# A change to a kernel

A Trainium2 kernel in raw Bass. Each change is traced through the code before it is run; then its result is given, and at the end why.

## The inputs

The reference program's inputs, by name, type and shape:

~~~text
x: float32 [3125, 128]
src: int32 [103125]
dst: int32 [103125]
edge_attr_32: float32 [103125, 32]
edge_weight: float32 [103125]
L0_gnn_W: float32 [32, 128]
L0_gnn_b: float32 [32]
L0_gnn_att_src: float32 [4, 32]
L0_gnn_att_dst: float32 [4, 32]
L2_gnn_w_in: float32 [128, 64]
L2_gnn_b_in: float32 [64]
L2_gnn_w_f1: float32 [32, 64]
L2_gnn_b_f1: float32 [64]
L2_gnn_w_f2: float32 [64, 64]
L2_gnn_b_f2: float32 [64]
L2_gnn_w_o1: float32 [64, 128]
L2_gnn_b_o1: float32 [128]
L2_gnn_w_o2: float32 [128, 128]
L2_gnn_b_o2: float32 [128]
L3_gnn_WQ: float32 [128, 128]
L3_gnn_bQ: float32 [128]
L3_gnn_WK: float32 [128, 128]
L3_gnn_bK: float32 [128]
L3_gnn_WV: float32 [128, 128]
L3_gnn_bV: float32 [128]
L3_gnn_WO: float32 [128, 128]
L3_gnn_bO: float32 [128]
L3_gnn_W1: float32 [128, 128]
L3_gnn_b1: float32 [128]
L3_gnn_W2: float32 [128, 128]
L3_gnn_b2: float32 [128]
L3_gnn_ln1_g: float32 [128]
L3_gnn_ln1_b: float32 [128]
L3_gnn_ln2_g: float32 [128]
L3_gnn_ln2_b: float32 [128]
~~~

## The kernel

This version passes the check below. Parts that the changes do not touch are left out, as marked.

~~~python
from contextlib import ExitStack
import math
import concourse.bass as bass
from concourse import mybir
F32 = mybir.dt.float32
BF16 = mybir.dt.bfloat16
F16 = mybir.dt.float16
I16 = mybir.dt.int16
I32 = mybir.dt.int32
U32 = mybir.dt.uint32
ALU = mybir.AluOpType
ACT = mybir.ActivationFunctionType
# ... lines 13 to 18 stand in the diff
D = 128
E = 103125
NCH = 7
CH = 448
NP = NCH * CH
HALF = NP // 2
NB = 112
NBLK = NP // NB
BPC = CH // NB
TILES = -(-E // P)
LASTE = E - (TILES - 1) * P
G = 13
BODY = 2 * G
ITERS = TILES // BODY
IB = -(-TILES // P)
H0 = 4
O0 = 32
R = 32
F2 = 64
NH = 8
HD = D // NH
SUB = 4
SUBS = [(k, min(SUB, G - k)) for k in range(0, G, SUB)]
# ... lines 42 to 47 left out
WIN = 64
BPSUM = 512
FAR = 10000.0
CREDIT = BODY
# ... lines 52 to 73 left out
def build(nc, t, out):
    ctx = ExitStack()
    with ctx:
        def sb(name, shape, dt):
            return ctx.enter_context(nc.sbuf_tensor(name, shape, dt))
        def sem(name):
            return ctx.enter_context(nc.semaphore(name))
        tab_a = nc.dram_tensor("tab_a", (NP, 2 * H0), F32).ap()
# ... lines 82 to 84 left out
        tab_q = nc.dram_tensor("tab_q", (NP, D), F32).ap()
        win_d = nc.dram_tensor("win_d", (IB * P, 2), I16).ap()
        tab_kv = nc.dram_tensor("tab_kv", (NP, 2 * D), F32).ap()
        acc = ctx.enter_context(nc.psum_tensor("acc", [P, NCH, 512], F32))
        small = ctx.enter_context(nc.psum_tensor("small", [P, 512], F32))
        def nodes(ap):
# ... lines 91 to 93 left out
        va = sb("va", [P, NP], F32)
# ... lines 95 to 99 left out
        dst_key = sb("dst_key", [P, TILES], F16)
# ... lines 101 to 104 left out
        ed = sb("ed", [P, TILES * H0], F32)
        e4 = ed[:, :]
        ga = sb("ga", [P, 2, G, 2 * D], F32)
        gb = sb("gb", [P, 2, G, D], F32)
        msg = sb("msg", [P, G * D], F32)
        res = sb("res", [P, G * D], F32)
        parts = sb("parts", [P, 2, 3, G * D], BF16)
        sc = sb("sc", [P, G, NH], F32)
# ... lines 113 to 122 left out
        win_off = sb("win_off", [1, 2 * TILES], I16)
        covered = sb("covered", [1, 1], I32)
# ... lines 125 to 129 left out
        onehot = sb("onehot", [P, 2, NP], BF16)
        alpha = sb("alpha", [P, G * H0], F32)
        ex = sb("ex", [P, G, NH], F32)
        exv = sb("exv", [P, G, NH], F32)
        zacc = sb("zacc", [P, G, NH], F32)
# ... lines 135 to 148 stand in the diff
        sel = sb("sel", [3 * H0, H0], F32)
        headm = sb("headm", [P, NH], F32)
        colred = sb("colred", [P, 4], F32)
        zsum = sb("zsum", [P, NH], F32)
        zall = sb("zall", [P, NH], F32)
        zrec = sb("zrec", [P, NH], F32)
# ... lines 155 to 168 left out
        at = 0
        for name, width in (("L0_gnn_b", O0), ("L2_gnn_b_in", F2), ("L2_gnn_b_f2", F2),
                            ("L3_gnn_bQ", D), ("L3_gnn_bK", D), ("L3_gnn_bV", D)):
# ... lines 172 to 180 left out
        node_step = sem("node_step")
        loaded = sem("loaded")
        idx_loaded = sem("idx_loaded")
        pads_set = sem("pads_set")
        tab_done = sem("tab_done")
        out_done = sem("out_done")
        const_step = sem("const_step")
        const_v = sem("const_v")
        cov_ready = sem("cov_ready")
        win_step = sem("win_step")
        win_dma = sem("win_dma")
        z_part = sem("z_part")
        z_ready = sem("z_ready")
        attr_in = [sem("attr_in0"), sem("attr_in1")]
        attr_used = sem("attr_used")
        flt_T = sem("flt_T")
        flt_Tc = sem("flt_Tc")
        flt_h = sem("flt_h")
        flt_abs = sem("flt_abs")
        flt_exp = sem("flt_exp")
        flt_ln = sem("flt_ln")
        flt_hid = sem("flt_hid")
        flt_W = sem("flt_W")
        flt_m = sem("flt_m")
        def heads(ap):
            return ap.rearrange("p (t h) -> p t h", h=H0)
        e4h, lkh = heads(e4), heads(lk)
        def e4h_at(tile):
            return heads(ed[:, bass.ds(tile * H0, G * H0)])
        def exp_group(b):
            return parts[:, b, 0, 0:G * 3 * H0].rearrange("p (k h) -> p k h", k=G)
        def msg_wide(b):
# ... lines 213 to 215 left out
        def res_of(m):
            f = m.shape[2]
            return res[:, 0:G * f].rearrange("p (k f) -> p k f", f=f)
        def parts_wide(b):
            return [parts[:, b, s, :].rearrange("p (k f) -> p k f", f=D) for s in range(3)]
        def parts_narrow(b):
# ... lines 222 to 244 stand in the diff
        LASTQ = NBLK // NCH - 1
        def begin(eng, name):
            if AT[name] > 1:
                eng.wait_ge(node_step, AT[name] - 1)
        def dram_tab(table):
            return table.rearrange("(b p) f -> p b f", p=NB)
# ... lines 251 to 264 left out
        def _(sp):
            sp.wait_ge(pads_set, 2)
            for dst_ap, src_ap in loads:
                sp.dma_start(dst_ap, src_ap).then_inc(loaded, 16)
            whole = (IB - 1) * P
            last = TILES - 1 - whole
            for name, staged, after, pads in (("dst", stage_i, None, 2), ("src", stage_i, "dst_f", 3),
                                              ("edge_weight", stage_f, "src_copy", 4)):
                if after:
                    sp.wait_ge(node_step, AT[after])
                    sp.wait_ge(pads_set, pads)
# ... lines 276 to 280 left out
                sp.dma_start(staged[last:last + 1, IB - 1, 0:LASTE],
                             v[(whole + last) * P:E].rearrange("(r e) -> r e", r=1)).then_inc(idx_loaded, 16)
            sp.wait_ge(win_step, WIN_OFFS)
            sp.dma_start(win_d.rearrange("(b r) w -> r b w", r=P), win_st[:, :, :]).then_inc(win_dma, 16)
            sp.wait_ge(win_dma, 16)
            sp.dma_start(win_off[:, :], win_d[0:TILES, :].rearrange("(o t) w -> o (t w)", o=1)).then_inc(win_dma, 16)
# ... lines 287 to 293 stand in the diff
            begin(sp, "passE")
            av = t["edge_attr_32"]
            def attributes(b, first, edges):
                if b == 0:
                    sp.dma_start(gb[:, b, :, 0:R], av[bass.ds(first, G * P), :].rearrange("(k e) f -> e k f", e=P))\
# ... lines 299 to 307 left out
            with sp.Fori(1, ITERS - 1) as i:
                for b in range(2):
                    sp.wait_ge(attr_used, i * 2 + (b - 1))
                    attributes(b, i * (BODY * P) + b * G * P, P)
            for b in range(2):
                sp.wait_ge(attr_used, (ITERS - 1) * 2 + b - 1)
# ... lines 314 to 317 left out
            sp.wait_ge(node_step, AT[f"fin_cp{LASTQ}"])
            sp.dma_start(out[0:FULL * NB, :].rearrange("(b p) f -> p b f", p=NB), tabs[:, 0:FULL, :])\
                .then_inc(out_done, 16)
            sp.dma_start(out[FULL * NB:N, :], tabs[0:REST, FULL, :]).then_inc(out_done, 16)
            sp.wait_ge(out_done, 32)
        @block.gpsimd
        def _(pool):
            count = [0]
            def link(ins):
                count[0] += 1
                ins.then_inc(const_step, 1)
# ... lines 329 to 341 left out
            nc.gpsimd.iota(iota_i, pattern=[[1, NP]], base=-HALF, channel_multiplier=0).then_inc(node_step, 1)
            def gather(q, tables):
                pool.sem_inc(q.taken, 2)
                with pool.Fori(0, ITERS) as i:
                    for b in range(2):
                        pool.wait_ge(q.taken, i * 2 + (b + 1))
                        pool.nop(nofuse=True)
                        for table, idx, staged, buf, width in tables:
                            nc.gpsimd.tensor_copy(staged[:, b, :], idx[:, bass.ds(i * BODY + b * G, G)])\
                                .then_inc(q.idx_staged, 1)
                        pool.wait_ge(q.idx_staged, (i * 2 + (b + 1)) * len(tables))
                        pool.nop(nofuse=True)
                        for k in range(G):
                            for table, idx, staged, buf, width in tables:
                                nc.gpsimd.indirect_dma_start(
                                    buf[:, b, k, 0:width], None, table[:, :],
                                    bass.IndirectOffsetOnAxis(ap=staged[:, b, k:k + 1].bitcast(U32), axis=0))\
                                    .then_inc(q.gathered[b], 16)
            begin(pool, "win_flag")
            nc.gpsimd.partition_all_reduce(colred[:, 1:2], colred[:, 0:1], P, RMAX).then_inc(node_step, 1)
# ... lines 362 to 368 stand in the diff
            gather(pC, [(tab_w, *by_src, ga, O0 + H0)])
            pool.wait_ge(tab_done, 48)
            gather(pD, [(tab_h, *by_src, ga, D)])
# ... lines 372 to 378 stand in the diff
        def _(act):
            def stage(name, *args, **kw):
                begin(act, name)
                nc.scalar.activation(*args, **kw).then_inc(node_step, 1)
            def layernorm(n):
                stage(f"{n}_square", vb[:, :], va[:, :], ACT.Square)
                stage(f"{n}_std", nodes(vb[:, :]), acc[:, :, 0:CH], ACT.Sqrt, bias=eps_col[:, 0:1])
            def table(n, width, done):
                for r in range(LASTQ + 1):
                    begin(act, f"{n}_cp{r}")
                    if r == 0:
# ... lines 390 to 395 stand in the diff
                act.wait_ge(q.msg, g1)
                act.wait_ge(q.oh_used, i * BODY + (b * G + CREDIT - G))
                nc.scalar.activation(first, source(b), ACT.Copy).then_inc(q.part1, 1)
                act.wait_ge(q.rest1, g1)
                nc.scalar.activation(second, res_of(source(b)), ACT.Copy).then_inc(q.part2, 1)
            layernorm("ln0")
# ... lines 402 to 407 stand in the diff
            stage("exp_b2", exp_parts[:, :, H0:2 * H0], lkh, ACT.Copy)
            begin(act, "passB")
            with act.Fori(0, ITERS) as i:
                for b in range(2):
                    act.wait_ge(pB.oh_used, i * BODY + (b * G + CREDIT - G))
                    act.nop(nofuse=True)
                    nc.scalar.activation(exp_group(b), exp_parts[:, bass.ds(i * BODY + b * G, G), :], ACT.Copy)\
                        .then_inc(pB.part3, 1)
# ... lines 416 to 423 left out
            with act.Fori(0, ITERS) as i:
                for b in range(2):
                    act.wait_ge(pD.gathered[b], pD.have_rows(i))
                    act.wait_ge(pD.oh_used, i * BODY + (b * G + CREDIT - G))
                    nc.scalar.activation(parts_wide(b)[0], ga[:, b, :, 0:D], ACT.Copy).then_inc(pD.part1, 1)
                    act.wait_ge(pD.rest1, i * 2 + (b + 1))
                    nc.scalar.activation(parts_wide(b)[1], res_of(msg_wide(b)), ACT.Copy).then_inc(pD.part2, 1)
# ... lines 431 to 433 left out
            with act.Fori(0, ITERS) as i:
                for b in range(2):
                    for s, (k0, k) in enumerate(SUBS):
                        n1 = i * (2 * NSUB) + (b * NSUB + s + 1)
                        act.wait_ge(flt_T, n1)
                        nc.scalar.activation(attrT[:, 0:k * P], small[0:R, 0:k * P], ACT.Copy).then_inc(flt_Tc, 1)
# ... lines 440 to 458 left out
            table("tq", D, 4)
            table("tk", D, 5)
            table("tv", D, 6)
            begin(act, "passF")
# ... lines 463 to 471 stand in the diff
            table("fin", D, 7)
        @block.vector
        def _(dve):
            def step(ins):
                ins.then_inc(node_step, 1)
            def split(q, i, b, source, widths, credit=0):
                g1 = i * 2 + (b + 1)
                first, second, third = widths(b)
                dve.wait_ge(q.part1, g1)
                nc.vector.tensor_tensor(res_of(source(b)), source(b), first, ALU.subtract).then_inc(q.rest1, 1)
                dve.wait_ge(q.part2, g1)
                nc.vector.tensor_tensor(third, res_of(source(b)), second, ALU.subtract).then_inc(q.part3, 1)
                dve.wait_ge(q.part3, g1)
            def onehots(q, i, b, key):
                for k in range(G):
                    onehot_tile(q, i, b * G + k, key)
            def onehot_tile(q, i, n, key):
                dve.wait_ge(q.oh_used, i * BODY + (n - 1 + CREDIT))
                nc.vector.tensor_scalar(onehot[:, n % 2, :], iota_h[:, :], key[:, bass.ds(i * BODY + n, 1)], None,
                                        ALU.is_equal).then_inc(q.oh_ready, 1)
            def both_ways(run):
                dve.wait_ge(cov_ready, 1)
                with dve.If(dve.value_load(covered[0:1, 0:1], min_val=0, max_val=1)):
                    run(onehots_win)
                with dve.Else():
                    run(lambda q, i, b: onehots(q, i, b, dst_key))
            def onehots_win(q, i, b):
                dve.wait_ge(q.oh_used, i * BODY + (b * G + CREDIT - G))
                for w, key in enumerate((key_a, key_b)):
                    ins = nc.vector.tensor_tensor(
                        onehot_win(b, w), iota_w[:, :].unsqueeze(1).broadcast_to([P, G, WIN]),
                        key[:, bass.ds(i * BODY + b * G, G)].unsqueeze(2).broadcast_to([P, G, WIN]), ALU.is_equal)
                ins.then_inc(q.oh_ready, 1)
# ... lines 505 to 515 left out
            def windows():
                n = [0]
                def link(ins):
                    n[0] += 1
                    ins.then_inc(win_step, 1)
                    dve.wait_ge(win_step, n[0])
                first, last, ca, cb, lim, base_a, base_b, off = (wtmp[:, j, :] for j in range(8))
                ka, kb = (v[:, 0:EC].rearrange("p (b e) -> p b e", e=P) for v in (va, vb))
                def each(x):
                    return x.unsqueeze(2).broadcast_to([P, IB, P])
                begin(dve, "win")
                link(nc.vector.tensor_scalar(ka, stage_f[:, :, :], 0.0, 2.0 * NP, ALU.is_lt, ALU.mult))
                link(nc.vector.tensor_tensor(ka, ka, stage_f[:, :, :], ALU.add))
                link(nc.vector.tensor_reduce(first, ka, AXX, ALU.min))
                link(nc.vector.tensor_reduce(last, stage_f[:, :, :], AXX, ALU.max))
                for node, chunk in ((first, ca), (last, cb)):
                    link(nc.vector.tensor_scalar(chunk, node, float(CH), None, ALU.is_ge))
                    for c in range(2, NCH):
                        link(nc.vector.scalar_tensor_tensor(out=chunk, in0=node, scalar=float(c * CH), in1=chunk,
                                                            op0=ALU.is_ge, op1=ALU.add))
                link(nc.vector.tensor_scalar(lim, ca, float(CH), float(CH - WIN), ALU.mult, ALU.add))
                link(nc.vector.tensor_tensor(base_a, first, lim, ALU.min))
                link(nc.vector.tensor_scalar(lim, cb, float(CH), None, ALU.mult))
                link(nc.vector.scalar_tensor_tensor(out=base_b, in0=last, scalar=1.0 - WIN, in1=lim,
                                                    op0=ALU.add, op1=ALU.max))
                for w, (chunk, base) in enumerate(((ca, base_a), (cb, base_b))):
                    link(nc.vector.scalar_tensor_tensor(out=off, in0=chunk, scalar=float(BPSUM - CH), in1=base,
                                                        op0=ALU.mult, op1=ALU.add))
                    link(nc.vector.tensor_copy(win_st[:, :, w], off))
                assert n[0] == WIN_OFFS
                link(nc.vector.tensor_tensor(ka, stage_f[:, :, :], each(base_a), ALU.subtract))
                link(nc.vector.tensor_scalar(kb, ka, float(WIN), FAR, ALU.is_lt, ALU.mult))
                link(nc.vector.tensor_tensor(kb, kb, stage_f[:, :, :], ALU.add))
                link(nc.vector.tensor_tensor(kb, kb, each(base_b), ALU.subtract))
                link(nc.vector.tensor_reduce(first, kb, AXX, ALU.min))
                link(nc.vector.tensor_reduce(colred[:, 0:1], first, AXX, ALU.min))
                step(nc.vector.tensor_scalar(colred[:, 0:1], colred[:, 0:1], -1.0, None, ALU.mult))
                for half, key in (("ka", key_a), ("kb", key_b)):
                    begin(dve, f"{half}_copy")
                    step(nc.vector.tensor_copy(key[:, :].rearrange("p (b e) -> p b e", e=P), acc[:, 0:IB, 0:P]))
                nc.vector.tensor_scalar(covered[:, :], colred[0:1, 1:2], 0.0, None, ALU.is_le).then_inc(cov_ready, 1)
# ... lines 557 to 559 left out
            nc.vector.memset(ones_bf[:, :], 1.0)
            nc.vector.memset(ones_row[:, :], 1.0)
            nc.vector.memset(zero_bf[:, :], 0.0)
            nc.vector.memset(gb[:, :, :, :], 0.0)
            nc.vector.memset(eps_col[:, :], EPS).then_inc(const_v, 1)
# ... lines 565 to 570 stand in the diff
            for name, array, pads, n_in in (("dst", dstf, 0.0, 1), ("src", srcf, 0.0, 2), ("w", ew[:, :], None, 3)):
                begin(dve, f"{name}_f")
                dve.wait_ge(idx_loaded, 48 * n_in)
                if name == "w":
# ... lines 575 to 590 left out
            nc.vector.tensor_copy(src_idx[:, :], srcf[:, 0:TILES])
            step(nc.vector.tensor_scalar(padneg[:, :], dstf[:, TILES - 1:TILES], 0.0, -BIG, ALU.is_lt, ALU.mult))
            begin(dve, "wT_copy")
            nc.vector.tensor_copy(attT[:, :], small[0:O0, 0:2 * H0])
# ... lines 595 to 609 stand in the diff
            step(nc.vector.scalar_tensor_tensor(out=e4, in0=e4, scalar=0.2, in1=e4, op0=ALU.mult, op1=ALU.max))
            begin(dve, "logit_max")
            step(nc.vector.tensor_reduce(colred[:, 0:1], e4, AXX, ALU.max))
            begin(dve, "logit_neg")
            step(nc.vector.tensor_scalar(colred[:, 2:3], colred[:, 1:2], -1.0, None, ALU.mult))
# ... lines 615 to 628 left out
            def edges_C(targets):
                with dve.Fori(0, ITERS) as i:
                    for b in range(2):
                        g1 = i * 2 + (b + 1)
                        dve.wait_ge(pC.gathered[b], pC.have_rows(i))
                        dve.nop(nofuse=True)
                        nc.vector.tensor_tensor(alpha[:, :].rearrange("p (k h) -> p k h", h=H0), e4h_at(i * BODY + b * G),
                                                ga[:, b, :, O0:O0 + H0], ALU.mult).then_inc(pC.weight, 1)
                        dve.wait_ge(pC.weight, g1)
                        dve.nop(nofuse=True)
                        nc.vector.tensor_tensor(
# ... lines 640 to 642 left out
                            ALU.mult).then_inc(pC.msg, 1)
                        dve.wait_ge(pC.msg, g1)
                        dve.sem_inc(pC.taken, 1)
# ... lines 646 to 652 left out
            def edges_D(targets):
                with dve.Fori(0, ITERS) as i:
                    for b in range(2):
                        g1 = i * 2 + (b + 1)
# ... lines 657 to 676 left out
            def filter_messages(i, b, s):
                n1 = i * (2 * NSUB) + (b * NSUB + s + 1)
                k0, kn = SUBS[s]
                dve.wait_ge(flt_ln, n1)
                nc.vector.scalar_tensor_tensor(out=hid[:, 0:kn * P], in0=hid_r[:, 0:kn * P], scalar=-LOG2,
                                               in1=hid_e[:, 0:kn * P], op0=ALU.add, op1=ALU.add).then_inc(flt_hid, 1)
                if s == 0:
                    dve.wait_ge(pE.gathered[b], pE.have_rows(i))
                dve.wait_ge(flt_W, n1)
                dve.nop(nofuse=True)
                for j in range(kn):
                    k = k0 + j
                    ins = nc.vector.scalar_tensor_tensor(
# ... lines 690 to 692 left out
                ins.then_inc(flt_m, 1)
            def messages_done(i, b):
                dve.wait_ge(flt_m, i * (2 * NSUB) + ((b + 1) * NSUB + 1))
                dve.sem_inc(pE.msg, 1)
                dve.sem_inc(pE.taken, 1)
# ... lines 698 to 717 left out
            step(nc.vector.scalar_tensor_tensor(out=nodes(xT[:, :]), in0=acc[:, :, 0:CH], scalar=col("L2_gnn_b_o2"),
                                                in1=nodes(xT[:, :]), op0=ALU.add, op1=ALU.add))
            layernorm("ln3", xT[:, :], True)
            begin(dve, "passF")
            def edges_F(targets):
# ... lines 723 to 755 stand in the diff
            step(nc.vector.tensor_reduce(zsum[:, :], zacc[:, :, :].rearrange("p k h -> p h k"), AXX, ALU.add))
            begin(dve, "z_recip")
            step(nc.vector.reciprocal(zrec[:, :], zall[:, :]))
            begin(dve, "z_head")
            step(nc.vector.tensor_tensor(zhm[:, :], headm[:, :], zrec[:, :], ALU.mult))
# ... lines 761 to 779 left out
        def _(pe):
            mm = nc.tensor.matmul
            acc_row = acc[:, :, :].rearrange("p c n -> p (c n)")
            def dense(name, w, x):
                begin(pe, name)
                for c in range(NCH):
                    ins = mm(acc[0:w.shape[1], c, 0:CH], w, x[:, c * CH:(c + 1) * CH], start=True, stop=True)
                ins.then_inc(node_step, 1)
# ... lines 788 to 790 left out
            def table(n, x, w, bias=None):
                for r in range(LASTQ + 1):
                    begin(pe, f"{n}_mm{r}")
                    for j in range(NCH):
                        xb = x[:, (r * NCH + j) * NB:(r * NCH + j + 1) * NB]
                        if w is None:
                            ins = nc.tensor.transpose(acc[0:NB, j, 0:D], xb, ident[:, :])
# ... lines 798 to 801 left out
                        ins = mm(o, xb, w, start=bias is None, stop=True)
                    ins.then_inc(node_step, 1)
# ... lines 804 to 806 left out
            def close_acc(rows_out):
                for c in range(NCH):
                    ins = mm(acc[0:rows_out, c, 0:CH], zero_bf[:, 0:rows_out], zero_bf[:, :], start=False, stop=True)
                ins.then_inc(node_step, 1)
            def scatter_tile(q, stationaries, i, b, k):
                n = b * G + k
                pe.wait_ge(q.oh_ready, i * BODY + (n + 1))
                for st in stationaries(b, k):
                    for c in range(NCH):
# ... lines 816 to 857 stand in the diff
            def narrow(b, k):
                return [parts[:, b, 0, k * D:(k + 1) * D], parts[:, b, 1, k * F2:(k + 1) * F2]]
            begin(pe, "x_T")
            pe.wait_ge(loaded, LOADED)
            for blk in range(NBLK):
                j = blk % BPC
                ins = nc.tensor.transpose(acc[:, blk // BPC, j * NB:(j + 1) * NB], tabs[:, blk, :], ident[0:NB, 0:NB])
            ins.then_inc(node_step, 1)
            for name, staged in (("dst_T", stage_f), ("ka_T", va), ("kb_T", vb), ("src_T", stage_f), ("w_T", stage_f)):
# ... lines 867 to 869 left out
                for j in range(IB):
                    ins = nc.tensor.transpose(acc[:, j, 0:P], staged[:, j, :], ident[:, :])
                ins.then_inc(node_step, 1)
            begin(pe, "wT_T")
            nc.tensor.transpose(small[0:O0, 0:2 * H0], att[:, :], ident[0:2 * H0, 0:2 * H0])
            nc.tensor.transpose(small[:, 64:64 + O0], w0[:, :], ident[0:O0, 0:O0]).then_inc(node_step, 1)
            layernorm("ln0", xT)
# ... lines 877 to 893 stand in the diff
                n1 = i * (2 * NSUB) + (b * NSUB + s + 1)
                k0, kn = SUBS[s]
                if s == 0:
                    pe.wait_ge(attr_in[b], (i + 1) * (16 * (b + 1)))
                pe.wait_ge(flt_m, n1)
                for j in range(kn):
                    ins = nc.tensor.transpose(small[0:R, j * P:(j + 1) * P], gb[:, b, k0 + j, 0:R], ident[:, :])
                ins.then_inc(flt_T, 1)
            def attr_hidden(i, b, s):
# ... lines 903 to 905 left out
                if s == NSUB - 1:
                    pe.sem_inc(attr_used, 1)
                mm(small[0:F2, 0:kn * P], w_f1[:, :], attrT[:, 0:kn * P], start=True, stop=True).then_inc(flt_h, 1)
            def attr_filter(i, b, s):
# ... lines 910 to 912 left out
                for j in range(kn):
                    o = small[:, j * F2:(j + 1) * F2]
                    mm(o, ones_row[0:1, :], ROW["L2_gnn_b_f2"], start=True, stop=False)
                    ins = mm(o, hid[:, j * P:(j + 1) * P], w_f2[:, :], start=False, stop=True)
                ins.then_inc(flt_W, 1)
            def edges_E(i, last):
                for b in range(2):
                    ahead = None if last and b == 1 else (i + b, 1 - b)
                    pe.wait_ge(pE.part3, i * 2 + (b + 1))
# ... lines 922 to 926 left out
            pe.sem_inc(flt_m, 1)
            pe.sem_inc(pE.oh_used, CREDIT)
# ... lines 929 to 934 left out
            edges_E(ITERS - 1, True)
            close_acc(P)
            dense("o1_mm", w_o1[:, :], va)
            dense("o2_mm", w_o2[:, :], va)
# ... lines 939 to 945 stand in the diff
            dense("w2_mm", wsq[:, 5, :], va)
            layernorm("ln5", hT)
            table("fin", xT, None)
# ... lines 949 to 968 left out
~~~

## The check

Each version is built for the chip and then run in the instruction-level simulator with its race detector on. The run must end, and the outputs must be finite and agree with the reference within bounds. A version can fail by a data race, a semaphore race, a deadlock, NaN or inf, wrong values, a read of memory that it has not written, or a refusal by the build. The simulator fills memory that was never written with NaN and refuses most reads of bytes that still belong to an earlier tile. The race detector takes semaphore waits and drains, with what follows from them, as order. Queue order serves between TensorE's matmuls and transposes, except in the row-tile case below; on another engine it does not order a compute instruction's write after an earlier compute instruction's read, whatever the distance. It also counts as data races, when nothing orders them, two engines on one PSUM bank and 32-partition quadrant, reads included; two matmuls from different row tiles of one tiling mode into one bank and quadrant; and two Pool instructions in which different Q7 cores both read or both write the same 16 partitions, the cores being counted from each operand's start partition. A wait on an engine's compute instruction covers its earlier compute instructions. Most reads of SBUF or PSUM bytes last written under another tensor's name are refused, padding included.

## Change 1, to the kernel above

~~~diff
--- before.py
+++ after.py
@@ -13,6 +13,7 @@
 RMAX = bass.bass_isa.ReduceOp.max
 RADD = bass.bass_isa.ReduceOp.add
 AXX = mybir.AxisListType.X
+SP_ENGINE = mybir.EngineType.SP
 PE_ENGINE = mybir.EngineType.PE
 P = 128
 N = 3125
@@ -135,14 +136,21 @@
         attrT, hid, hid_r, hid_e = (vb[0:rows_, n * SUB * P:(n + 1) * SUB * P]
                                     for n, rows_ in enumerate((R, F2, F2, F2)))
         oh_flat = onehot[:, :, :].rearrange("p a n -> p (a n)")
+        def onehot_wins(b):
+            return oh_flat[:, b * G * 2 * WIN:(b + 1) * G * 2 * WIN].rearrange("p (k w n) -> p k w n", w=2, n=WIN)
         def onehot_win(b, w):
-            at = (b * 2 + w) * G * WIN
-            return oh_flat[:, at:at + G * WIN].rearrange("p (k n) -> p k n", n=WIN)
+            return onehot_wins(b)[:, :, w, :]
+        ohT = va[:, 0:G * P]
+        win_rows = gb
+        WB = G // 2 + 1
+        def small_bf():
+            return small[:, :].bitcast(BF16)
         iota_i = vb[:, :].bitcast(I32)
         iota_h = sb("iota_h", [P, NP], F16)
         ident = sb("ident", [P, P], F32)
         avg = sb("avg", [P, P], F32)
         ones_bf = sb("ones_bf", [P, P], BF16)
+        ident_bf = sb("ident_bf", [P, P], BF16)
         ones_row = sb("ones_row", [1, P], F32)
         zero_bf = sb("zero_bf", [P, CH], BF16)
         eps_col = sb("eps_col", [P, 1], F32)
@@ -222,23 +230,38 @@
             both = parts[:, b, 0, :].rearrange("p (k f) -> p k f", f=D)
             return [both[:, :, 0:F2], both[:, :, F2:D], parts[:, b, 1, 0:G * F2].rearrange("p (k f) -> p k f", f=F2)]
         class Pass:
-            def __init__(self, q, gathers):
-                self.gathers = gathers
-                self.idx_staged = sem(f"idx_staged_{q}")
-                self.gathered = [sem(f"gathered0_{q}"), sem(f"gathered1_{q}")]
-                self.taken = sem(f"taken_{q}")
-                self.msg = sem(f"msg_{q}")
-                self.part1 = sem(f"part1_{q}")
-                self.rest1 = sem(f"rest1_{q}")
-                self.part2 = sem(f"part2_{q}")
-                self.part3 = sem(f"part3_{q}")
+            def __init__(self, q, gathers, parts=True, local=False, scores=0):
                 self.oh_ready = sem(f"oh_ready_{q}")
                 self.oh_used = sem(f"oh_used_{q}")
-                self.score = [sem(f"score{n}_{q}") for n in range(4)]
-                self.weight = sem(f"weight_{q}")
+                self.gathers = gathers
+                if gathers:
+                    self.idx_staged = sem(f"idx_staged_{q}")
+                    self.gathered = [sem(f"gathered0_{q}"), sem(f"gathered1_{q}")]
+                    self.taken = sem(f"taken_{q}")
+                self.part3 = sem(f"part3_{q}")
+                if parts:
+                    self.msg = sem(f"msg_{q}")
+                    self.part1 = sem(f"part1_{q}")
+                    self.rest1 = sem(f"rest1_{q}")
+                    self.part2 = sem(f"part2_{q}")
+                if scores:
+                    self.score = [sem(f"score{n}_{q}") for n in range(scores)]
+                    self.weight = sem(f"weight_{q}")
+                if local:
+                    self.rows_in = [sem(f"rows_in0_{q}"), sem(f"rows_in1_{q}")]
+                    self.rows_used = sem(f"rows_used_{q}")
+                    self.turned = sem(f"turned_{q}")
+                    self.turned_sb = sem(f"turned_sb_{q}")
+                    self.local = sem(f"local_{q}")
             def have_rows(self, i):
                 return (i + 1) * (16 * G * self.gathers)
-        pA, pB, pC, pD, pE, pF = (Pass(q, n) for q, n in zip("ABCDEF", (2, 0, 1, 1, 1, 2)))
+        pA = Pass("A", 1, parts=False, local=True)
+        pB = Pass("B", 0, parts=False)
+        pC = Pass("C", 1, scores=1)
+        pD = Pass("D", 1)
+        pE = Pass("E", 1)
+        pA_all = Pass("A_all", 2, parts=False)
+        pF_all = Pass("F_all", 2, scores=4)
         block = ctx.enter_context(nc.Block())
         FULL = N // NB
         REST = N - FULL * NB
@@ -287,7 +310,27 @@
             def store(table, width, stage, c0=0):
                 sp.wait_ge(node_step, AT[stage])
                 sp.dma_start(dram_tab(table)[:, :, c0:c0 + width], tabs[:, :, 0:width]).then_inc(tab_done, 16)
+            def window_rows(q, table, c0, width, into):
+                with sp.Fori(0, ITERS) as i:
+                    for b in range(2):
+                        sp.wait_ge(q.rows_used, i * 2 + (b + 1))
+                        _, offs = nc.values_load_multi_w_load_instructions(
+                            win_off[0:1, bass.ds((i * BODY + b * G) * 2, 2 * G)], engines=[SP_ENGINE],
+                            min_val=0, max_val=NCH * BPSUM - WIN,
+                            skip_runtime_bounds_check_because="windows() keeps them in the tile's chunk")
+                        for k in range(G):
+                            for w in range(2):
+                                off = offs[2 * k + w]
+                                row = nc.s_assert_within(
+                                    off - (off // BPSUM) * (BPSUM - CH), 0, NP - WIN,
+                                    skip_runtime_bounds_check_because="windows() keeps them among the nodes")
+                                sp.dma_start(win_rows[w * WIN:(w + 1) * WIN, b, k, into:into + width],
+                                             table[bass.ds(row, WIN), c0:c0 + width]).then_inc(q.rows_in[b], 16)
             store(tab_a, 2 * H0, f"ta_cp{LASTQ}")
+            sp.wait_ge(cov_ready, 1)
+            sp.wait_ge(tab_done, 16)
+            with sp.If(sp.value_load(covered[0:1, 0:1], min_val=0, max_val=1)):
+                window_rows(pA, tab_a, H0, H0, 0)
             store(tab_w, O0 + H0, "den_recip")
             store(tab_h, D, f"th_cp{LASTQ}")
             store(tab_2, F2, f"t2_cp{LASTQ}")
@@ -362,7 +405,11 @@
             by_src, by_dst = (src_idx, idx_a), (dst_idx, idx_b)
             pool.wait_ge(tab_done, 16)
             pool.wait_ge(node_step, AT["keys"])
-            gather(pA, [(tab_a, *by_src, ga, 2 * H0), (tab_a, *by_dst, gb, 2 * H0)])
+            pool.wait_ge(cov_ready, 1)
+            with pool.If(pool.value_load(covered[0:1, 0:1], min_val=0, max_val=1)):
+                gather(pA, [(tab_a, *by_src, ga, 2 * H0)])
+            with pool.Else():
+                gather(pA_all, [(tab_a, *by_src, ga, 2 * H0), (tab_a, *by_dst, gb, 2 * H0)])
             begin(pool, "logit_all")
             nc.gpsimd.partition_all_reduce(colred[:, 1:2], colred[:, 0:1], P, RMAX).then_inc(node_step, 1)
             pool.wait_ge(tab_done, 32)
@@ -372,7 +419,7 @@
             pool.wait_ge(tab_done, 64)
             gather(pE, [(tab_2, *by_dst, ga, F2)])
             pool.wait_ge(tab_done, 16 * 7)
-            gather(pF, [(tab_kv, *by_src, ga, 2 * D), (tab_q, *by_dst, gb, D)])
+            gather(pF_all, [(tab_kv, *by_src, ga, 2 * D), (tab_q, *by_dst, gb, D)])
             begin(pool, "z_all")
             nc.gpsimd.partition_all_reduce(zall[:, :], zsum[:, :], P, RADD).then_inc(node_step, 1)
         @block.scalar
@@ -390,6 +437,12 @@
                         act.wait_ge(tab_done, 16 * done)
                     nc.scalar.activation(tabs[:, r * NCH:(r + 1) * NCH, 0:width], acc[0:NB, :, 0:width], ACT.Copy)\
                         .then_inc(node_step, 1)
+            def turn_copy(q, i, b, s):
+                k0, k1 = (0, WB) if s == 0 else (WB, G)
+                act.wait_ge(q.turned, i * 4 + (b * 2 + s + 1))
+                act.wait_ge(q.rows_used, i * 2 + (b + 2))
+                nc.scalar.activation(ohT[:, k0 * P:k1 * P], small_bf()[:, 0:(k1 - k0) * P], ACT.Copy)\
+                    .then_inc(q.turned_sb, 1)
             def split(q, i, b, source, widths):
                 g1 = i * 2 + (b + 1)
                 first, second = widths(b)[0:2]
@@ -402,6 +455,13 @@
             stage("whT_cp", nodes(va[0:O0, :]), acc[0:O0, :, 0:CH], ACT.Identity, bias=col("L0_gnn_b"))
             table("ta", 2 * H0, 0)
             table("tw", O0, 1)
+            begin(act, "passA")
+            act.wait_ge(cov_ready, 1)
+            with act.If(act.value_load(covered[0:1, 0:1], min_val=0, max_val=1)):
+                with act.Fori(0, ITERS) as i:
+                    for b in range(2):
+                        for s in range(2):
+                            turn_copy(pA, i, b, s)
             stage("cnt_cp", nodes(cnt[:, :]), acc[:, :, 0:CH], ACT.Copy)
             stage("logit_exp", e4, e4, ACT.Exp, bias=colred[:, 2:3])
             stage("exp_b1", exp_parts[:, :, 0:H0], e4h, ACT.Copy)
@@ -463,9 +523,9 @@
             with act.Fori(0, ITERS) as i:
                 for b in range(2):
                     g1 = i * 2 + (b + 1)
-                    act.wait_ge(pF.score[3], g1)
-                    nc.scalar.activation(ex[:, :, :], sc[:, :, :], ACT.Exp).then_inc(pF.weight, 1)
-                    split(pF, i, b, msg_wide, parts_wide)
+                    act.wait_ge(pF_all.score[3], g1)
+                    nc.scalar.activation(ex[:, :, :], sc[:, :, :], ACT.Exp).then_inc(pF_all.weight, 1)
+                    split(pF_all, i, b, msg_wide, parts_wide)
             layernorm("ln4")
             stage("w1_relu", nodes(va[:, :]), acc[:, :, 0:CH], ACT.Relu, bias=col("L3_gnn_b1"))
             layernorm("ln5")
@@ -565,6 +625,7 @@
             begin(dve, "iota_h")
             dve.wait_ge(const_v, 1)
             nc.vector.tensor_scalar(iota_w[:, :], iota_i[:, 0:WIN], float(HALF), None, ALU.add)
+            nc.vector.tensor_copy(ident_bf[:, :], ident[:, :])
             step(nc.vector.tensor_copy(iota_h[:, :], iota_i))
             begin(dve, "x_copy")
             step(nc.vector.tensor_copy(nodes(xT[:, :]), acc[:, :, 0:CH]))
@@ -595,15 +656,28 @@
             step(nc.vector.tensor_copy(w0T[:, :], small[:, 64:64 + O0]))
             layernorm("ln0", xT[:, :], True)
             begin(dve, "passA")
-            def edges_A(targets):
+            def edges_A():
                 with dve.Fori(0, ITERS) as i:
                     for b in range(2):
+                        onehots_win(pA, i, b)
                         dve.wait_ge(pA.gathered[b], pA.have_rows(i))
+                        dve.wait_ge(pA.local, i * 2 + (b + 1))
+                        dve.nop(nofuse=True)
+                        nc.vector.tensor_tensor(e4h_at(i * BODY + b * G), ga[:, b, :, 0:H0], heads(small[:, 0:G * H0]),
+                                                ALU.add).then_inc(pA.taken, 1)
+            def edges_A_all():
+                with dve.Fori(0, ITERS) as i:
+                    for b in range(2):
+                        dve.wait_ge(pA_all.gathered[b], pA_all.have_rows(i))
                         dve.nop(nofuse=True)
                         nc.vector.tensor_tensor(e4h_at(i * BODY + b * G), ga[:, b, :, 0:H0], gb[:, b, :, H0:2 * H0],
-                                                ALU.add).then_inc(pA.taken, 1)
-                        targets(pA, i, b)
-            both_ways(edges_A)
+                                                ALU.add).then_inc(pA_all.taken, 1)
+                        onehots(pA_all, i, b, dst_key)
+            dve.wait_ge(cov_ready, 1)
+            with dve.If(dve.value_load(covered[0:1, 0:1], min_val=0, max_val=1)):
+                edges_A()
+            with dve.Else():
+                edges_A_all()
             begin(dve, "logit_pad")
             step(nc.vector.tensor_scalar(e4[:, (TILES - 1) * H0:], e4[:, (TILES - 1) * H0:], padneg[:, 0:1], None, ALU.add))
             begin(dve, "logit_leaky")
@@ -723,33 +797,33 @@
                 with dve.Fori(0, ITERS) as i:
                     for b in range(2):
                         g1 = i * 2 + (b + 1)
-                        dve.wait_ge(pF.gathered[b], pF.have_rows(i))
+                        dve.wait_ge(pF_all.gathered[b], pF_all.have_rows(i))
                         nc.vector.tensor_tensor(msg[:, :].rearrange("p (k f) -> p k f", f=D), gb[:, b, :, :],
-                                                ga[:, b, :, 0:D], ALU.mult).then_inc(pF.score[0], 1)
-                        dve.wait_ge(pF.score[0], g1)
+                                                ga[:, b, :, 0:D], ALU.mult).then_inc(pF_all.score[0], 1)
+                        dve.wait_ge(pF_all.score[0], g1)
                         nc.vector.tensor_reduce(sc[:, :, :].rearrange("p k h -> p (k h)"),
                                                 msg[:, :].rearrange("p (k f) -> p k f", f=HD), AXX, ALU.add)\
-                            .then_inc(pF.score[1], 1)
-                        dve.wait_ge(pF.score[1], g1)
+                            .then_inc(pF_all.score[1], 1)
+                        dve.wait_ge(pF_all.score[1], g1)
                         nc.vector.tensor_scalar(sc[:, :, :], sc[:, :, :], 1.0 / math.sqrt(HD), 5.0, ALU.mult, ALU.min)\
-                            .then_inc(pF.score[2], 1)
-                        dve.wait_ge(pF.score[2], g1)
-                        nc.vector.tensor_scalar(sc[:, :, :], sc[:, :, :], -5.0, None, ALU.max).then_inc(pF.score[3], 1)
-                        dve.wait_ge(pF.weight, g1)
+                            .then_inc(pF_all.score[2], 1)
+                        dve.wait_ge(pF_all.score[2], g1)
+                        nc.vector.tensor_scalar(sc[:, :, :], sc[:, :, :], -5.0, None, ALU.max).then_inc(pF_all.score[3], 1)
+                        dve.wait_ge(pF_all.weight, g1)
                         nc.vector.tensor_tensor(
                             msg[:, :].rearrange("p (k h o) -> p k h o", h=NH, o=HD),
                             ga[:, b, :, D:2 * D].rearrange("p k (h o) -> p k h o", o=HD),
-                            ex[:, :, :].unsqueeze(3).broadcast_to([P, G, NH, HD]), ALU.mult).then_inc(pF.msg, 1)
+                            ex[:, :, :].unsqueeze(3).broadcast_to([P, G, NH, HD]), ALU.mult).then_inc(pF_all.msg, 1)
                         nc.vector.scalar_tensor_tensor(
                             out=exv[:, :, :],
                             in0=dst_key[:, bass.ds(i * BODY + b * G, G)].unsqueeze(2).broadcast_to([P, G, NH]),
                             scalar=-HALF - 0.5, in1=ex[:, :, :], op0=ALU.is_gt, op1=ALU.mult).then_inc(z_part, 1)
                         dve.wait_ge(z_part, g1)
                         nc.vector.tensor_tensor(zacc[:, :, :], zacc[:, :, :], exv[:, :, :], ALU.add).then_inc(z_ready, 1)
-                        dve.wait_ge(pF.msg, g1)
-                        dve.sem_inc(pF.taken, 1)
-                        split(pF, i, b, msg_wide, parts_wide)
-                        targets(pF, i, b)
+                        dve.wait_ge(pF_all.msg, g1)
+                        dve.sem_inc(pF_all.taken, 1)
+                        split(pF_all, i, b, msg_wide, parts_wide)
+                        targets(pF_all, i, b)
             both_ways(edges_F)
             begin(dve, "z_sum")
             dve.wait_ge(z_ready, 2 * ITERS)
@@ -816,42 +890,75 @@
                         ins = mm(acc[0:st.shape[1], c, 0:CH], st, onehot[:, n % 2, c * CH:(c + 1) * CH],
                                  start=False, stop=False)
                 ins.then_inc(q.oh_used, 1)
-            def scatter(q, name, stationaries, rows_out, wait_parts, windows=False):
+            def all_nodes(q, stationaries):
+                with pe.Fori(0, ITERS) as i:
+                    for b in range(2):
+                        if stationaries is not counting:
+                            pe.wait_ge(q.part3, i * 2 + (b + 1))
+                        for k in range(G):
+                            scatter_tile(q, stationaries, i, b, k)
+            def window_offsets(i, b):
+                _, offs = nc.values_load_multi_w_load_instructions(
+                    win_off[0:1, bass.ds((i * BODY + b * G) * 2, 2 * G)], engines=[PE_ENGINE],
+                    min_val=0, max_val=NCH * BPSUM - WIN,
+                    skip_runtime_bounds_check_because="windows() keeps them in the tile's chunk")
+                return offs
+            def scatter_windows(q, stationaries, i, b, offs):
+                for k in range(G):
+                    for st in stationaries(b, k):
+                        for w in range(2):
+                            ins = mm(acc_row[0:st.shape[1], bass.ds(offs[2 * k + w], WIN)], st,
+                                     onehot_win(b, w)[:, k, :], start=False, stop=False)
+                ins.then_inc(q.oh_used, G)
+            def in_windows(q, stationaries):
+                with pe.Fori(0, ITERS) as i:
+                    for b in range(2):
+                        offs = window_offsets(i, b)
+                        pe.wait_ge(q.part3, i * 2 + (b + 1))
+                        pe.wait_ge(q.oh_ready, i * 2 + (b + 1))
+                        scatter_windows(q, stationaries, i, b, offs)
+            def turn(q, i, b):
+                for s, (k0, k1) in enumerate(((0, WB), (WB, G))):
+                    if s == 1:
+                        pe.wait_ge(q.turned_sb, i * 4 + (b * 2 + 1))
+                    for k in range(k0, k1):
+                        ins = nc.tensor.transpose(small_bf()[:, (k - k0) * P:(k - k0 + 1) * P],
+                                                  onehot_wins(b)[:, k, :, :].rearrange("p w n -> p (w n)"), ident_bf[:, :])
+                    ins.then_inc(q.turned, 1)
+            def counting(b, k):
+                return [ones_bf[:, :]]
+            def windows_A():
+                pe.sem_inc(pA.rows_used, 2)
+                with pe.Fori(0, ITERS) as i:
+                    for b in range(2):
+                        offs = window_offsets(i, b)
+                        pe.wait_ge(pA.oh_ready, i * 2 + (b + 1))
+                        pe.wait_ge(pA.taken, i * 2 + (b + 2))
+                        turn(pA, i, b)
+                        pe.wait_ge(pA.turned_sb, i * 4 + (b * 2 + 2))
+                        pe.wait_ge(pA.rows_in[b], (i + 1) * (16 * 2 * G))
+                        for k in range(G):
+                            ins = mm(small[:, k * H0:(k + 1) * H0], ohT[:, k * P:(k + 1) * P],
+                                     win_rows[:, b, k, 0:H0], start=True, stop=True)
+                        ins.then_inc(pA.local, 1)
+                        pe.wait_ge(pA.local, i * 2 + (b + 1))
+                        pe.sem_inc(pA.rows_used, 1)
+                        scatter_windows(pA, counting, i, b, offs)
+            def scatter(name, stationaries, rows_out, q, q_all, windows):
                 begin(pe, name)
-                pe.sem_inc(q.oh_used, CREDIT)
                 open_acc(rows_out)
-                def all_nodes():
-                    with pe.Fori(0, ITERS) as i:
-                        for b in range(2):
-                            if wait_parts:
-                                pe.wait_ge(q.part3, i * 2 + (b + 1))
-                            for k in range(G):
-                                scatter_tile(q, stationaries, i, b, k)
-                def in_windows():
-                    with pe.Fori(0, ITERS) as i:
-                        for b in range(2):
-                            _, offs = nc.values_load_multi_w_load_instructions(
-                                win_off[0:1, bass.ds((i * BODY + b * G) * 2, 2 * G)], engines=[PE_ENGINE],
-                                min_val=0, max_val=NCH * BPSUM - WIN,
-                                skip_runtime_bounds_check_because="windows() keeps them in the tile's chunk")
-                            if wait_parts:
-                                pe.wait_ge(q.part3, i * 2 + (b + 1))
-                            pe.wait_ge(q.oh_ready, i * 2 + (b + 1))
-                            for k in range(G):
-                                for st in stationaries(b, k):
-                                    for w in range(2):
-                                        ins = mm(acc_row[0:st.shape[1], bass.ds(offs[2 * k + w], WIN)], st,
-                                                 onehot_win(b, w)[:, k, :], start=False, stop=False)
-                            ins.then_inc(q.oh_used, G)
                 if windows:
                     pe.wait_ge(cov_ready, 1)
                     pe.wait_ge(win_dma, 32)
                     with pe.If(pe.value_load(covered[0:1, 0:1], min_val=0, max_val=1)):
-                        in_windows()
+                        pe.sem_inc(q.oh_used, CREDIT)
+                        windows()
                     with pe.Else():
-                        all_nodes()
+                        pe.sem_inc(q_all.oh_used, CREDIT)
+                        all_nodes(q_all, stationaries)
                 else:
-                    all_nodes()
+                    pe.sem_inc(q_all.oh_used, CREDIT)
+                    all_nodes(q_all, stationaries)
                 close_acc(rows_out)
             def wide(b, k):
                 return [parts[:, b, s, k * D:(k + 1) * D] for s in range(3)]
@@ -877,17 +984,17 @@
             dense("whT_mm", w0T[:, :], hT)
             table("ta", va[0:O0, :], attT[:, :])
             table("tw", hT, w0T[:, :], ROW["L0_gnn_b"])
-            scatter(pA, "passA", lambda b, k: [ones_bf[:, :]], P, False, windows=True)
-            scatter(pB, "passB", lambda b, k: [exp_group(b)[:, k, :]], 3 * H0, True)
+            scatter("passA", counting, P, pA, pA_all, windows_A)
+            scatter("passB", lambda b, k: [exp_group(b)[:, k, :]], 3 * H0, None, pB, None)
             begin(pe, "den_mm")
             for blk in range(NBLK):
                 ins = mm(small[0:NB, blk * H0:(blk + 1) * H0], va[0:3 * H0, blk * NB:(blk + 1) * NB], sel[:, :],
                          start=True, stop=True)
             ins.then_inc(node_step, 1)
-            scatter(pC, "passC", wide, P, True, windows=True)
+            scatter("passC", wide, P, pC, pC, lambda: in_windows(pC, wide))
             layernorm("ln1", xT)
             table("th", hT, None)
-            scatter(pD, "passD", wide, P, True, windows=True)
+            scatter("passD", wide, P, pD, pD, lambda: in_windows(pD, wide))
             layernorm("ln2", xT)
             table("t2", hT, w_in[:, :], ROW["L2_gnn_b_in"])
             def attr_T(i, b, s):
@@ -939,7 +1046,7 @@
             layernorm("ln3", xT)
             for n, name in ((0, "tq"), (1, "tk"), (2, "tv")):
                 table(name, hT, wsq[:, n, :], ROW["L3_gnn_b" + "QKV"[n]])
-            scatter(pF, "passF", wide, P, True, windows=True)
+            scatter("passF", wide, P, pF_all, pF_all, lambda: in_windows(pF_all, wide))
             dense("wo_mm", wsq[:, 3, :], va)
             layernorm("ln4", hT)
             dense("w1_mm", wsq[:, 4, :], hT)
~~~

### Trace

1. The diff, in order.
- `SP_ENGINE` is added. `onehot_wins` re-lays the window one-hots as (k, w, n). `ohT = va[:, 0:G*P]`, `win_rows = gb`, `WB = 7` and `small_bf()` are aliases. `ident_bf` is a new tensor of 256 B per partition.
- `Pass` allocates semaphores by flag; pA, pA_all, pB, pC, pD, pE and pF_all exist.
- SP: `window_rows` writes gb from tab_a inside an If on `covered`.
- Pool: pass A's gather is branched, into ga only or into ga and gb.
- ACT: `turn_copy` moves small to ohT.
- DVE: `ident_bf` copy; `edges_A` reads small; `edges_A_all`.
- PE: scatter is split into `all_nodes`, `in_windows` and `windows_A`; `turn` writes small.
- pF is renamed.

2. Shapes. `small` is [128, 512] F32, one 2 KiB bank, so 1024 bf16 columns. The first turn writes 7*128 = 896 columns and the second 6*128 = 768, so both fit. ohT takes 13*128 = 1664 of va's 3136 columns. One-hots take 2*13*128 = 3328 of 6272 bf16. win_rows has 2*64 = 128 partitions, filled by two DMAs per k. Local results take 13*4 = 52 columns of small. All fit.

3. Is the window product the right one? The slice `onehot_wins(b)[:, k, :, :]` is [edge, (w n)], 128 contiguous columns. Transposed, ohT holds (w n) on partitions and edges free, so the matmul gives edges x H0. Partitions `w*WIN..` hold window w's rows, in the same order. `windows()` adds FAR for an edge already in window a, so it cannot also match window b. Row: off = chunk*64 + base, base = chunk*448 + local, local at most 384, so `off//512` is the chunk and the row is base, 0 to 3072. Columns H0:2*H0 match the old `gb[:, b, :, H0:2 * H0]`. Pad edges match nothing and yield 0, and `logit_pad` follows. A window may now include pad nodes' rows of tab_a, times 0. Those rows are stored by `store`, since `dram_tab` covers all NP rows; the lines that set the input pads are left out.

4. PSUM flags and dtype. The transposes are bf16 in and bf16 out, unit step, 128 even elements, which the Trainium skill's PSUM page says land each at its own address. Each local matmul has `start=True, stop=True`; a later one clears the bits of the bank but not the data, and nothing accumulates. The DVE add takes one PSUM input and one SBUF input, which is legal. No problem here.

5. Does the first turn overwrite small while someone reads it? Group 0: PE waits taken >= 2, met by Pool's `sem_inc(q.taken, 2)`. DVE cannot add to taken before Pool's gathers, so no other increment meets it. Group 1 needs 3, which is DVE's add of group 0 done. Middle group i=15, b=0 needs 32: 2 + 30 groups, all earlier ones. Last, i=30, b=1: 63 = 2 + 61. So DVE's read precedes each rewrite.

6. Within a group: turn s=0 increments turned to 1; ACT waits 1, copies, turned_sb = 1. Turn s=1 waits turned_sb >= 1, then turned = 2; ACT copies, turned_sb = 2. PE waits 2 before the local matmuls. Group 1 expects turned 3, 4 and turned_sb 3, 4: `i*4 + b*2 + 1` and `+ 2` agree. PE and ACT never share small's bank and quadrants at once. DVE waits local >= 1, and then PE works only in acc's seven other banks. Closed.

7. Is ohT overwritten while PE reads it? ACT waits rows_used >= i*2+b+2. Group 0: 2, the initial credit. Group 1: 3, added after `pe.wait_ge(pA.local, 1)`, so the matmuls have completed. Earlier use of va: `ta` reads `va[0:O0, :]` on PE, before the transposes whose turned ACT waits on. Closed.

8. gb on SP: rows_used >= 1 and 2 open both buffers; i=1, b=0 needs 3, after group 0's matmuls. rows_in[b] climbs 26*16 = 416 a trip; PE waits (i+1)*416, the full count, ending at 12896. The next trip's DMAs wait for rows_used, so counts do not mix. The Vector memset of gb precedes cov_ready, which SP waits on.

9. Does SP read win_off before its DMA lands? SP itself waits only win_dma 16, then issues the second DMA and has no printed wait for 32. The Trainium skill's DMA page says only the full increment means landed, so issue order does not serve. But the load stands after `sp.wait_ge(q.rows_used, 1)`, and PE gives that credit in `windows_A`, after `pe.wait_ge(win_dma, 32)`. The order holds through PE. tab_a itself is covered by tab_done >= 16, and tab_w's store comes later on SP.

10. Deadlock? SP stays in window_rows until the second-to-last rows_used increments, then waits for `den_recip`, which is after pass A anyway. ACT's `tw` needs tab_done 16, given by tab_a's store before the If. DVE writes group g's one-hots before waiting for local g; oh_used for group 2 needs 39 = 26 + 13, given by PE's scatter of group 0, which needs no DVE step beyond it. Pool's i=1, b=0 needs taken 3. The chain advances.

11. One-hots: `scatter_windows` increments by G on the last matmul, after the transposes of the same buffer in PE order, so buffer reuse is covered. pA_all has its own credit in the Else branch, and all engines branch on one `covered` after cov_ready.

12. ident_bf: DVE copies ident after `begin(dve, "iota_h")`, which waits for Pool's iota; the lines that build ident are left out, though the printed `link` counter precedes the iota, and a wait covers earlier Pool instructions. The first PE reader comes many node_step stages later.

13. Removed semaphores: pB keeps part3 and oh; pC has weight; pD and pE have parts but no weight. Printed uses fit; `edges_D`'s body is partly left out. Total is 74 in place of 96. SP's 26 offset registers match what PE already loads, with temporaries added; the limit is not printed.

14. Weighing: no fault was met. The riskiest new access is SP's load of win_off, closed by `pe.wait_ge(win_dma, 32)` ahead of `pe.sem_inc(pA.rows_used, 2)`; next comes small's three-way reuse, closed by taken and turned_sb. What remains is the unseen ident lines and register use on SP. The forecast is a pass.

Verdict before the run: it passes the check (chance of passing: 75 in 100).

### Result

The version failed with a data race.

~~~text
RaceCondition: Single-core race (core 0)
READ(ed) without proper synchronization with prior op WRITE(ed) which is DVE instruction #250, but this READ is only synchronized with DVE instructions through #249.
Prior Instruction I-2512 : DVE TensorTensor out=[dt.float32@ed_set:R[DVE_tmp_2517][[3224, 128], [1, 52]]] in=[dt.float32@ga_set+3328:[[6656, 128], [256, 13], [1, 4]], dt.float32@small_set:[[512, 128], [1, 52]]] op=AluOpType.add  update:S[taken_A]++1
Current Instruction I-2811 : DVE TensorScalarPtr wait:S[node_step]>=49 out=[dt.float32@ed_set+3220:[[3224, 128], [1, 4]]] in=[dt.float32@ed_set+3220:[[3224, 128], [1, 4]], dt.float32@padneg_set:[[1, 128], [1, 1]]] op0=AluOpType.add reverse0=False op1=AluOpType.bypass reverse1=False apply_transpose=False is_tensor_scalar_addr=False is_scalar_tensor_tensor=False is_tensor_tensor_scan=False negate_second_output=False  update:S[node_step]++1
~~~

## Trying a fix

The message says that `logit_pad` (I-2811) reads `ed` while ordered only after DVE #249; the write is DVE #250, the add of `edges_A` (I-2512). `begin(dve, "logit_pad")` waits node_step 49, which follows PE's pass A. The old code issued one-hots after each add, so PE's last `oh_ready` wait covered it. The change puts `onehots_win(pA, i, b)` before the add. PE's last `taken` wait is 30*2+1+2 = 63: two credits and 61 adds, while there are 62. Nothing waits for the last. A repair can make DVE wait for 2 + 2*ITERS = 64 before `logit_pad`. It belongs in `edges_A`, since the other branch never increments `taken_A`; `edges_A_all` still ends with one-hots that PE waits for.

~~~diff
--- before.py
+++ after.py
@@ -666,4 +666,5 @@
                         nc.vector.tensor_tensor(e4h_at(i * BODY + b * G), ga[:, b, :, 0:H0], heads(small[:, 0:G * H0]),
                                                 ALU.add).then_inc(pA.taken, 1)
+                dve.wait_ge(pA.taken, 2 * ITERS + 2)
             def edges_A_all():
                 with dve.Fori(0, ITERS) as i:
~~~

`taken_A` ends at exactly 64, two from Pool and 62 from the adds, so the wait ends and orders every write of `ed` before `logit_pad`. It cannot deadlock: the last add needs only gathers, PE's local product and PE's waits on earlier adds. Later writers of `small` and `ga` stand behind `logit_pad` through node_step. The remaining risk is a fault after pass A that this one hid; the later passes change little beyond names, so a pass is likely. Chance of passing: 86 in 100.

The patched version passed the check.

The run confirms that a wait for 64 after the loop orders the last add before `logit_pad`; the patched version was not run on a chip. The patch cures the fault and gives up no overlap of the loop. A wait for the same count on PE at the end of `windows_A`, ahead of `close_acc`, would serve too; it must stay in that branch, since the other never increments `taken_A`. In the forecast, "needs only gathers" is too narrow: `onehots_win`, with its `oh_used` wait on PE's scatter, also precedes that add.

## Why change 1 failed

By the check's rule, queue order serves between TensorE's matmuls and transposes, the row-tile case apart, but not between compute instructions on DVE, so two DVE compute instructions need a semaphore wait or a drain, or an order that follows from one, between write and read; before the change, PE's wait for the one-hots behind the add supplied it, through node_step. The Trainium skill's VectorE page agrees: its DRAIN does not make a same-engine read-after-write safe. On a chip, a late last gather can put the reader directly behind the add, which could then read stale logits (not run).

The trace in hindsight. Step 5 is true as far as it goes but stopped short. It worked out "Last, i=30, b=1: 63 = 2 + 61" and concluded "DVE's read precedes each rewrite". That holds for `small`, but the step never asked who consumes the adds' output in `ed`.

Step 3 passed over the reader with "`logit_pad` follows" and asked for no semaphore between it and the add.

Step 1 did not record that the add and the one-hots had changed places, which the removed `targets(pA, i, b)` after the add shows. Comparing that line with `onehots_win(pA, i, b)` at the top of the new loop, and the final total of `taken` with the largest wait on it, would have shown the race before the run.

Step 14's "no fault was met" falls with these. Step 10 has a harmless miscount: SP's last wait on `rows_used` is for 62 of a final 64, which is the third-to-last increment, not the second-to-last.

To carry over. When a change reorders a loop body so that a different instruction comes last, compare the semaphore's final total with the largest value any engine waits for. Then check that the reader after the loop, even on the same VectorE queue, is ordered behind the final trip's last write.
